# A change to a kernel

A Trainium2 kernel in raw Bass. Each change is traced through the code before it is run; then its result is given, and at the end why.

## The inputs

The reference program's inputs, by name, type and shape:

~~~text
L0_attn_x: float32 [2, 1024, 128]
L0_attn_Wq: float32 [128, 128]
L0_attn_bq: float32 [128]
L0_attn_Wk: float32 [128, 128]
L0_attn_bk: float32 [128]
L0_attn_Wv: float32 [128, 128]
L0_attn_bv: float32 [128]
L0_attn_Wo: float32 [128, 128]
L0_attn_bo: float32 [128]
L0_ffn_ln1_w: float32 [128]
L0_ffn_ln1_b: float32 [128]
L0_ffn_ln2_w: float32 [128]
L0_ffn_ln2_b: float32 [128]
L0_ffn_smha_sim: float32 [128, 8]
L0_ffn_smha_gates: float32 [8]
L0_ffn_q_proj: float32 [8, 128, 128]
L0_ffn_k_proj: float32 [8, 128, 128]
L0_ffn_v_proj: float32 [8, 128, 128]
L0_ffn_o_proj: float32 [8, 128, 128]
L0_ffn_moe_sim: float32 [128, 8]
L0_ffn_moe_gates: float32 [8]
L0_ffn_w1: float32 [8, 128, 128]
L0_ffn_w2: float32 [8, 128, 128]
~~~

## The kernel

This version passes the check below. Parts that the changes do not touch are left out, as marked.

~~~python
from contextlib import ExitStack
import concourse.bass as bass
from concourse import mybir
ALU = mybir.AluOpType
ACT = mybir.ActivationFunctionType
AX = mybir.AxisListType
F32 = mybir.dt.float32
F32R = mybir.dt.float32r
BF16 = mybir.dt.bfloat16
P = 128
EPS = 1e-5
MASKED = -3.0e38
def preln_layer(nc, x, Wq, bq, Wk, bk, Wv, bv, Wo, bo, ln1_w, ln1_b, ln2_w, ln2_b,
                smha_sim, smha_gates, q_proj, k_proj, v_proj, o_proj, moe_sim, moe_gates, w1, w2, out):
    NB, S, C = x.shape
    NH = 16
    D = C // NH
    NE = q_proj.shape[0]
    NT = S // P
    HALF = 512
    NHF = S // HALF
    TPH = HALF // P
    PT = NB * TPH
    assert C == P and NB == 2 and NE * C == 1024 and NT == 8
    GH = 4
    NG = NH // GH
# ... lines 27 to 47 stand in the diff
            return stack.enter_context(nc.sbuf_tensor(name, shape, dt))
        def sem(name):
            return ctx.enter_context(nc.semaphore(name))
        ps = ctx.enter_context(nc.psum_tensor("ps", [P, 8, 512], F32))
        psf = ps[:, :, :].rearrange("p a b -> p (a b)")
        ident = tensor("ident", [P, P], F32)
        identb = tensor("identb", [P, P], BF16)
        maskb = tensor("maskb", [P, P], BF16)
        spread = tensor("spread", [P, NE, P], BF16)
        before = tensor("before", [P, NE, NE], BF16)
        ones = tensor("ones", [P, P], F32)
# ... lines 59 to 61 left out
        bcol = tensor("bcol", [P, 4], F32)
        lncol = tensor("lncol", [P, 4], F32)
        bv_row = tensor("bv_row", [P, P], F32)
        bo_row = tensor("bo_row", [P, P], F32)
        gates = tensor("gates", [P, 2, NE], F32)
        sims = tensor("sims", [P, 4, NE], F32)
        simsq = tensor("simsq", [P, 2 * NE], F32)
        simn2 = tensor("simn2", [P, 2 * NE], F32)
        simrn = tensor("simrn", [P, 2 * NE], F32)
        wnat = tensor("wnat", [P, 4, P], F32)
        wT = tensor("wT", [P, 4, P], F32)
        X = tensor("X", [P, NB * NT, P], F32)
        U = tensor("U", [P, NB * NT, P], F32)
        nT = tensor("nT", [P, NB * S], F32)
# ... lines 76 to 78 left out
        powout = tensor("powout", [P, NB, 2, NT], F32)
        tmp8 = tensor("tmp8", [P, 4, NT], F32)
        sumq = tensor("sumq", [P, NB * NHF], F32)
        sumx = tensor("sumx", [P, NB], F32)
        cvec = tensor("cvec", [P, NB], F32)
        cvecb = tensor("cvecb", [P, NB, P], F32)
        row_add = tensor("row_add", [P, NB, P], F32)
        whi = tensor("whi", [P, NW, NE * C], F32R)
        wlo = tensor("wlo", [P, NW, NE * C], F32R)
        HT = tensor("HT", [P, NB * S], F32)
        wraw = tensor("wraw", [P, 2, NE * C], F32)
        SQ = wraw[:, 0, :]
        RP = tensor("RP", [P, NHF, PT, 3 * NE], BF16)
        RPT = tensor("RPT", [P, NHF, S], BF16)
        rw = tensor("rw", [P, NHF, PT, NE], F32)
        gt = tensor("gt", [P, NHF, 3, PT, NE], F32)
        cmp_ = wraw[:, 1, :].bitcast(BF16)[:, 0:2 * PT * NE * NE].rearrange("p (t i j e) -> p t i j e", t=2, i=PT, j=NE)
        g1 = tensor("g1", [P, 6, PT], F32)
# ... lines 97 to 103 stand in the diff
        vst = tensor("vst", [P, 2, NT, GH, 32], F32, early)
        tanhs = tensor("tanhs", [P, 4, 2, HALF], F32, early)
        hout = tensor("hout", [P, 2, HALF], F32, early)
        early.close()
        HS = tensor("HS", [P, NB * NT, P], F32)
        sring = tensor("sring", [P, 3, HALF], F32)
        shi = tensor("shi", [P, 3, HALF], F32R)
        slo = tensor("slo", [P, 3, HALF], F32R)
        qT = tensor("qT", [P, NB * NHF, HALF], F32)
        kT = tensor("kT", [P, NB * NHF, HALF], F32)
        vT = tensor("vT", [P, 2, HALF], F32)
        V = tensor("V", [P, NB * NT, P], F32)
        prob = tensor("prob", [P, 2, S], F32)
# ... lines 117 to 119 left out
        rwn = tensor("rwn", [P, NHF, PT, NE], F32)
        ahi = tensor("ahi", [P, NB * S], F32R)
        alo = tensor("alo", [P, NB * S], F32R)
        gel = tensor("gel", [P, 2, HALF], F32)
# ... lines 124 to 128 left out
        s_small = sem("small_loaded")
        s_const = sem("consts_made")
        s_id = sem("ident_made")
        s_pool = sem("pool_step")
        s_dve = sem("dve_step")
        s_powin = sem("pow_inputs")
        s_pow = sem("pow_results")
        s_xn = sem("xn_ready")
        s_job = sem("job_products")
# ... lines 138 to 148 stand in the diff
        s_tanh = sem("tanh_done")
        s_pair = sem("tanh_pairs_used")
        s_head = sem("heads_emptied")
        s_ht = [sem(f"heads_moved{u}") for u in range(2)]
        s_wraw = [sem(f"wraw_loaded{u}") for u in range(2)]
        s_wsplit = sem("weights_split")
        s_o1 = sem("out_proj_ready")
# ... lines 156 to 165 left out
        s_rpT = sem("rw_partsT")
        s_rpt = sem("rpt_ready")
        s_bc = sem("bcast_ready")
        s_s = sem("scaled_ready")
        s_shi = sem("scaled_hi")
        s_slo = sem("scaled_lo")
        s_mm = sem("steps_done")
# ... lines 173 to 178 stand in the diff
        s_rows = sem("logit_rows_ready")
        s_rowsc = sem("logit_rows_copied")
        s_rwn = sem("gates_over_rowsum")
        s_op2 = sem("oproj_second_ready")
        s_esc = sem("experts_scaled")
        s_pool2 = sem("pool_sums")
        s_qk = sem("qk_copied")
# ... lines 186 to 204 left out
        s_moe = sem("moe_copied")
        s_mtr = sem("moe_turned")
        s_fin = sem("fin_ready")
        s_out = [sem(f"out_stored{u}") for u in range(2)]
        SCORES = 3 + NHF * NG * NT * 2
        NS = NB * NHF * NE
        LAG = 3
# ... lines 212 to 218 stand in the diff
                  logits=10, exp=10, ranks=11, weights=12, rw=13, rpt=14)
        ring_jobs = []
        for m in range(NB * NHF):
            for e in range(NE):
                ring_jobs.append(("bc", m, e))
                if e == 3 and m:
                    ring_jobs.append(("v", m - 1, 0))
        RING = {j: n for n, j in enumerate(ring_jobs)}
# ... lines 227 to 229 left out
        LOGITS_T = (((7, 7), (5, 6)), ((0, 1), (5, 6)))
        LOGITS = ((7, 7), (2, 7))
        RW_TURNED = (7, 7, 2, 7)
        def op_bank(T, k):
            if T < PT:
# ... lines 235 to 238 left out
        def place(T):
            m = T // TPH
            return m % NB, m // NB * TPH + T % TPH
        def tile_of(b, i):
            return (i // TPH * NB + b) * TPH + i % TPH
        def score_bank(T):
            if T < PT:
# ... lines 246 to 252 left out
        def pt_until(T):
            return sum(1 for j in ptjobs if j[0] <= T)
        GR = 4 * NE
        def rows_of(c):
            return U[0:2 * GR, c * PT:(c + 1) * PT, :].rearrange("p i c -> p (i c)")
        def toks(c, b):
            return slice(c * S + b * HALF, c * S + (b + 1) * HALF)
        block = ctx.enter_context(nc.Block())
        @block.sync
        def _(sp):
            xv = x.rearrange("b (i p) c -> b p i c", p=P)
            for c in range(NHF):
                for b in range(NB):
                    m = c * NB + b
                    sp.dma_start(X[:, m * TPH:(m + 1) * TPH, :], xv[b, :, c * TPH:(c + 1) * TPH]).then_inc(s_x[c], 16)
                if c == 0:
                    for n, w in enumerate((Wq, Wk, Wv, Wo)):
                        sp.dma_start(wnat[:, n, :], w).then_inc(s_wnat, 16)
            def load_weight(n):
                if n >= 2:
                    sp.wait_ge(s_wsplit, n - 1)
                src = (q_proj, k_proj, v_proj, o_proj, w1, w2)[n]
                sp.dma_start(wraw[:, n % 2, :].rearrange("p (e n) -> p e n", e=NE),
# ... lines 276 to 306 stand in the diff
                sp.wait_ge(s_head, 2 + G + 1)
                half, g = divmod(G, NG)
                for j in range(GH):
                    for b in range(NB):
                        h = g * GH + j
                        sp.dma_start(HT[D * h:D * h + D, toks(half, b)],
                                     hout[32 * j + D * b:32 * j + D * b + D, G % 2, :]).then_inc(s_ht[G % 2], 16)
            ov = out.rearrange("b (i p) c -> b p i c", p=P)
            for m in range(NB * NHF):
                c, b = divmod(m, NB)
                sp.wait_ge(s_fin, m + 1)
                sp.dma_start(ov[b, :, c * TPH:(c + 1) * TPH, :],
                             fin[:, m * TPH:(m + 1) * TPH, :]).then_inc(s_out[m % 2], 16)
            for u in range(2):
                sp.wait_ge(s_out[u], 16 * NB * NHF // 2)
        @block.gpsimd
        def _(pool):
            pool.memset(ident[:, :], 0.0).then_inc(s_pool, 1)
            pool.memset(warm[:, :], 0.0).then_inc(s_const, 1)
# ... lines 326 to 329 left out
            pool.memset(ones[:, :], 1.0).then_inc(s_const, 1)
            pool.memset(start[:, 0:1], 0.0).then_inc(s_pair, 2)
            pool.memset(start[:, 1:2], 0.0).then_inc(s_head, 2)
            pool.memset(sims[:, 2:4, :], 0.0).then_inc(s_simz, 1)
# ... lines 334 to 337 left out
            pool.memset(identb[:, :], 0.0).then_inc(s_pool, 1)
            pool.memset(vst[:, 0, :, :, :], 0.0).then_inc(s_const, 1)
            pool.memset(vst[:, 1, :, :, :], 0.0).then_inc(s_const, 1)
            def power(n, o, i):
                pool.wait_ge(s_powin, n)
                pool.tensor_tensor(o, i, minus_half[:, 0:i.shape[1]], ALU.pow).then_inc(s_pow, 1)
            def flat(t, b):
# ... lines 345 to 350 stand in the diff
            pool.affine_select(out=maskb[:, :], in_=maskb[:, :], compare_op=ALU.is_ge, fill=MASKED,
                               base=0, pattern=[[-1, P]], channel_multiplier=1).then_inc(s_const, 1)
            pool.affine_select(out=before[:, :, :], in_=before[:, :, :], compare_op=ALU.is_gt, fill=0.0,
                               base=0, pattern=[[1, NE], [-1, NE]], channel_multiplier=0).then_inc(s_const, 1)
            for a in range(3):
                if a:
                    pool.wait_ge(s_pool, 6 + a)
                pool.affine_select(out=spread[:, :, :], in_=spread[:, :, :], compare_op=ALU.not_equal, fill=1.0,
                                   base=-NE * a, pattern=[[-1, NE], [0, P]], channel_multiplier=1)\
                    .then_inc(s_pool if a < 2 else s_const, 1)
            power(3, simrn[:, :], simn2[:, :])
            def residual(b):
                pool.wait_ge(s_y, b + 1)
                pool.wait_ge(s_o1, 4)
                for i in range(NT):
                    ins = pool.tensor_scalar(HS[:, b * NT + i, :], X[:, b * NT + i, :],
                                             powout[:, b, 0, i:i + 1], powin[:, b, 1, i:i + 1],
                                             ALU.mult, ALU.add)
                ins.then_inc(s_hs, 1)
            def direction(b, n):
                power(n, g1[:, 2 * b + 1, :], g1[:, 2 * b, :])
            def low(n):
# ... lines 373 to 375 left out
                pool.tensor_tensor(slo[:, n % 3, :], sring[:, n % 3, :], shi[:, n % 3, :].bitcast(F32),
                                   ALU.subtract).then_inc(s_slo, 1)
            def add_scaled(T):
                pool.wait_ge(s_esc, T + 1)
                t = eterm[:, T % 2]
                pool.tensor_tensor(t[:, 0:2, :], t[:, 0:2, :], t[:, 2:4, :], ALU.add).then_inc(s_pool2, 1)
                pool.wait_ge(s_pool2, 2 * T + 1)
                pool.tensor_tensor(t[:, 0, :], t[:, 0, :], t[:, 1, :], ALU.add).then_inc(s_pool2, 1)
                pool.wait_ge(s_pool2, 2 * T + 2)
                pool.wait_ge(s_acc, T + 1)
                pool.tensor_tensor(HS[:, T, :], HS[:, T, :], t[:, 0, :], ALU.add).then_inc(s_added, 1)
            def sum_residuals(b):
                pool.wait_ge(s_added, (b + 1) * NT)
                xb = X[:, b * NT:(b + 1) * NT, :]
                pool.tensor_tensor(xb, xb, HS[:, b * NT:(b + 1) * NT, :], ALU.add).then_inc(s_xh, 1)
            def n2_low(b):
                pool.wait_ge(s_n2hi, b + 1)
                sl = slice(b * S, (b + 1) * S)
                pool.tensor_tensor(alo[:, sl], nT[:, sl], ahi[:, sl].bitcast(F32), ALU.subtract).then_inc(s_n2lo, 1)
# ... lines 395 to 426 left out
        def _(act):
            act.dma_start(bcol[:, 0:1], bq.rearrange("(p a) -> p a", a=1)).then_inc(s_small, 16)
            act.dma_start(bcol[:, 1:2], bk.rearrange("(p a) -> p a", a=1)).then_inc(s_small, 16)
            act.dma_start(bcol[:, 2:3], bv.rearrange("(p a) -> p a", a=1)).then_inc(s_small, 16)
            for n, a in enumerate((ln1_w, ln1_b, ln2_w, ln2_b)):
                act.dma_start(lncol[:, n:n + 1], a.rearrange("(p a) -> p a", a=1)).then_inc(s_small, 16)
            for t, a in ((bv_row, bv), (bo_row, bo)):
                act.dma_start(t[:, :], a.rearrange("(a c) -> a c", a=1).to_broadcast([P, P])).then_inc(s_small, 16)
            for n, a in enumerate((smha_gates, moe_gates)):
                act.dma_start(gates[:, n, :], a.rearrange("(a c) -> a c", a=1).to_broadcast([P, NE]))\
                    .then_inc(s_small, 16)
            for n, a in enumerate((smha_sim, moe_sim)):
                act.dma_start(sims[:, n, :], a).then_inc(s_small, 16)
            act.wait_ge(s_const, 1)
            act.activation(warm[:, 1:2], warm[:, 0:1], ACT.Tanh).then_inc(s_tanh, 3)
            nq = 0
            for n, (what, b, h, e) in enumerate(JOBS):
                if e != "act":
                    continue
                act.wait_ge(s_job, n + 1)
                src = ps[:, n % 8, :]
                if what == "wT":
                    act.activation(wT[:, :, :].rearrange("p a b -> p (a b)"), src, ACT.Copy).then_inc(s_jact, 1)
                elif what == "xT":
                    act.activation(nT[:, toks(b, h)], src, ACT.Copy).then_inc(s_jact, 1)
                else:
# ... lines 453 to 456 left out
                    if nq == 0:
                        act.wait_ge(s_small, 16 * 13)
                    if nq >= 2:
                        act.wait_ge(s_rest, nq - 1)
                    if sign < 0 and c == 0:
                        act.wait_ge(s_sums, 1)
                    act.activation(q32[:, nq % 2, :], src, ACT.Identity, bias=bias, scale=sign)
                    act.activation(parts[:, t, 0, b, c * HALF:(c + 1) * HALF], src, ACT.Identity,
                                   bias=bias, scale=sign).then_inc(s_jact, 1)
# ... lines 466 to 491 left out
            def squares(part, b):
                act.wait_ge(s_nT, 2 * part + b)
                act.activation(SQ[:, 0:S], nT[:, b * S:(b + 1) * S], ACT.Square).then_inc(s_sq, 1)
            def n2_high(b):
                act.activation(ahi[:, b * S:(b + 1) * S], nT[:, b * S:(b + 1) * S], ACT.Copy).then_inc(s_n2hi, 1)
# ... lines 497 to 520 left out
            def attn_hi(q):
                act.wait_ge(s_av, 2 * q + 2)
                act.activation(ahi[:, q * HALF:(q + 1) * HALF], ps[:, HEADS, :], ACT.Copy).then_inc(s_ahi, 1)
# ... lines 524 to 546 left out
            def scale_experts(T):
# ... lines 548 to 552 left out
                for e in range(NE // 2):
                    ins = act.activation(eterm[:, T % 2, e, :], ps[:, op_bank(T, 1), e * P:(e + 1) * P], ACT.Copy,
                                         scale=rwn[:, b, i, NE // 2 + e:NE // 2 + e + 1])
                ins.then_inc(s_esc, 1)
# ... lines 557 to 582 left out
            for n in range(NS):
# ... lines 584 to 591 left out
                if n == MH["exp"]:
                    gate_exp(1, 1)
        @block.vector
        def _(dve):
            steps = [0]
            def link(ins):
                steps[0] += 1
                ins.then_inc(s_dve, 1)
                dve.wait_ge(s_dve, steps[0])
            def statistics(src, b):
                for i in range(NT):
                    last = dve.bn_stats(stats[:, b * NT + i, :], src[:, b * NT + i, :])
                link(last)
                for i in range(NT):
# ... lines 606 to 648 stand in the diff
                for b in range(NB):
                    n = JOB[("v", c, b)]
                    dve.wait_ge(s_job, n + 1)
                    for k in range(TPH):
                        last = dve.scalar_tensor_tensor(
                            out=VP[:, c * TPH + k, :, b * D:(b + 1) * D],
                            in0=ps[:, n % 8, k * P:(k + 1) * P].rearrange("p (h d) -> p h d", d=D),
                            scalar=0.5 if b == 0 else -0.5,
                            in1=cvecb[:, b, :].rearrange("p (h d) -> p h d", d=D), op0=ALU.mult, op1=ALU.add)
                    last.then_inc(s_jdve, 1)
            jd = emptied(JOB[("v", 1, 1)])[1]
            dve.wait_ge(s_jdve, jd)
            dve.wait_ge(s_const, 4)
            def stage_v(G):
                if G >= 2:
                    dve.wait_ge(s_pair, 2 + NT * (G - 1))
                g = G % NG
# ... lines 666 to 702 stand in the diff
                dve.tensor_tensor(wlo[:, n, :], wraw[:, n % 2, :], whi[:, n, :].bitcast(F32),
                                  ALU.subtract).then_inc(s_wsplit, 1)
            for n in range(NW):
                split_weight(n)
            def take_heads(G):
                if G >= 2:
                    dve.wait_ge(s_ht[G % 2], 16 * GH * NB * (G // 2))
                dve.wait_ge(s_pair, 2 + NT * (G + 1))
                dve.tensor_copy(hout[:, G % 2, :], ps[:, 6 + (G % 2 if G < NG else 0), :]).then_inc(s_head, 1)
                if G + 2 < NHF * NG:
                    stage_v(G + 2)
            def add_x1(c):
                for b in range(NB):
                    m = c * NB + b
                    dve.wait_ge(s_o1, m + 1)
                    xb = X[:, m * TPH:(m + 1) * TPH, :].rearrange("p a b -> p (a b)")
                    dve.tensor_tensor(xb, ps[:, OUT1[c][b], :], xb, ALU.add).then_inc(s_x1, 1)
            def x1_statistics(b):
                dve.wait_ge(s_x1, NB * (b + 1))
                m_, v_ = statistics(X, b)
                link(dve.tensor_scalar(powin[:, b, 0, :], v_, EPS, None, ALU.add))
                link(dve.reciprocal(tmp8[:, 0, :], powin[:, b, 0, :]))
                link(dve.tensor_tensor(tmp8[:, 1, :], tmp8[:, 0, :], v_, ALU.mult))
                dve.tensor_scalar(powin[:, b, 1, :], tmp8[:, 1, :], EPS, None, ALU.add).then_inc(s_powin, 1)
            def x1_norms(b):
                dve.wait_ge(s_pow, 4 + 2 * b)
                link(dve.tensor_tensor(tmp8[:, 2 + b, :], powout[:, b, 0, :], powout[:, b, 1, :], ALU.mult))
                dve.scalar_tensor_tensor(out=powin[:, b, 1, :], in0=mv[:, b * NT:(b + 1) * NT, 0], scalar=-1.0,
                                         in1=powout[:, b, 0, :], op0=ALU.mult, op1=ALU.mult).then_inc(s_y, 1)
                normalise(b, tmp8[:, 2 + b, :], s_u)
            def normed_early(b):
                dve.wait_ge(s_uT, b + 1)
                dve.tensor_scalar(nT[:, toks(0, b)], ps[:, 7, :], lncol[:, 0:1], lncol[:, 1:2],
                                  ALU.mult, ALU.add).then_inc(s_nTe, 1)
                dve.wait_ge(s_nTe, b + 1)
                sl = toks(0, b)
                dve.tensor_tensor(SQ[:, sl], nT[:, sl], nT[:, sl], ALU.mult).then_inc(s_sqe, 1)
# ... lines 740 to 747 left out
            def gate_norm(part, b):
                dve.wait_ge(s_log, 2 * part + b + 1)
                L = ps[:, LOGITS[part][b], :].rearrange("p (i e) -> p i e", e=2 * GR)
                dve.tensor_scalar(g1[:, 2 * b, :], L[:, :, GR], 1e-24, None, ALU.max).then_inc(s_powin, 1)
            def gate_logits(part, b, npow):
                lg, gr, ex = gt[:, b, 0, :, :], gt[:, b, 1, :, :], gt[:, b, 2, :, :]
                L = ps[:, LOGITS[part][b], :].rearrange("p (i e) -> p i e", e=2 * GR)[:, :, part * NE:(part + 1) * NE]
                dve.wait_ge(s_pow, npow)
                link(dve.tensor_tensor(lg, L, wide(g1[:, 2 * b + 1, :]), ALU.mult))
                link(dve.tensor_tensor(lg, lg, gates[:, part:part + 1, :].to_broadcast(full), ALU.subtract))
                link(dve.tensor_scalar(gr, lg, 0.0, None, ALU.max))
                link(dve.tensor_reduce(g1[:, 4, :], gr, AX.X, ALU.max))
                dve.tensor_tensor(ex, gr, wide(g1[:, 4, :]), ALU.subtract).then_inc(s_gex, 1)
                others = lg.unsqueeze(2).to_broadcast([P, NT, NE, NE])
                own = lg.unsqueeze(3).to_broadcast([P, NT, NE, NE])
                dve.tensor_tensor(cmp_[:, 0], others, own, ALU.is_gt)
                link(dve.tensor_tensor(cmp_[:, 1], others, own, ALU.is_equal))
            def gate_ranks(b):
                lg, gr, ss = gt[:, b, 0, :, :], gt[:, b, 1, :, :], g1[:, 5, :]
                link(dve.tensor_tensor(cmp_[:, 1], cmp_[:, 1],
                                       before[:, :, :].unsqueeze(1).to_broadcast([P, NT, NE, NE]), ALU.mult))
                link(dve.tensor_tensor(cmp_[:, 0], cmp_[:, 0], cmp_[:, 1], ALU.add))
                link(dve.tensor_reduce(lg, cmp_[:, 0], AX.X, ALU.add))
                link(dve.tensor_scalar(ss, g1[:, 4, :], 0.0, None, ALU.is_le))
                link(dve.scalar_tensor_tensor(out=lg, in0=lg, scalar=2.0, in1=wide(ss), op0=ALU.is_lt, op1=ALU.mult))
                link(dve.scalar_tensor_tensor(out=lg, in0=gr, scalar=0.0, in1=lg, op0=ALU.is_gt, op1=ALU.max))
            def gate_weights(part, b):
                lg, ex, ss = gt[:, b, 0, :, :], gt[:, b, 2, :, :], g1[:, 5, :]
                dve.wait_ge(s_gexo, 2 * part + b + 1)
                link(dve.tensor_tensor(ex, ex, lg, ALU.mult))
                link(dve.tensor_reduce(ss, ex, AX.X, ALU.add))
                link(dve.reciprocal(ss, ss))
                r = rw[:, b, :, :]
                link(dve.tensor_tensor(r, ex, wide(ss), ALU.mult))
                rp = RP[:, b, :, :]
                link(dve.tensor_copy(rp[:, :, 0:NE], r))
                link(dve.tensor_tensor(lg, r, rp[:, :, 0:NE], ALU.subtract))
                link(dve.tensor_copy(rp[:, :, NE:2 * NE], lg))
                dve.tensor_tensor(rp[:, :, 2 * NE:3 * NE], lg, rp[:, :, NE:2 * NE], ALU.subtract).then_inc(s_rp, 1)
            def rpt_copy(n, b):
                dve.wait_ge(s_rpT, n)
                dve.tensor_copy(RPT[0:3 * NE, b, :], ps[0:3 * NE, RW_TURNED[n - 1], :].bitcast(BF16))\
# ... lines 790 to 795 stand in the diff
            x1_norms(0)
            for b in range(NB):
                normed_early(b)
            take_heads(5)
            for b in range(NB):
                copy_rows(0, 0, b)
            gate_norm(0, 0)
# ... lines 803 to 809 left out
            def maxima(T):
# ... lines 811 to 813 left out
                link(dve.tensor_reduce(mx[:, 0, T:T + 1], psf[:, col:col + (i + 1) * P], AX.X, ALU.max))
                dve.tensor_scalar(mx[:, 1, T:T + 1], mx[:, 0, T:T + 1], -SMAX_SCALE, None,
                                  ALU.mult).then_inc(s_nb, 1)
            def attn_low(q):
                dve.wait_ge(s_ahi, q + 1)
                sl = slice(q * HALF, (q + 1) * HALF)
                dve.tensor_tensor(alo[:, sl], ps[:, HEADS, :], ahi[:, sl].bitcast(F32),
                                  ALU.subtract).then_inc(s_alo, 1)
# ... lines 822 to 826 left out
            for r, (kind, m, e) in enumerate(ring_jobs):
# ... lines 828 to 837 left out
                dve.tensor_tensor(sring[:, n % 3, :], ps[:, RING0 + r % 2, :], nT[:, toks(b, hf)],
                                  ALU.mult).then_inc(s_s, 1)
# ... lines 840 to 865 left out
            dve.tensor_copy(V[:, m * TPH:(m + 1) * TPH, :].rearrange("p a b -> p (a b)"), ps[:, 2, :]).then_inc(s_v, 1)
            def gates_over_rowsum(b):
                dve.wait_ge(s_exp, (b + 1) * NT)
                own = rowsum[:, b * NT:(b + 1) * NT]
                link(dve.reciprocal(own, own))
                dve.tensor_tensor(rwn[:, b], rw[:, b], own.unsqueeze(2).to_broadcast([P, NT, NE]),
                                  ALU.mult).then_inc(s_rwn, 1)
                dve.wait_ge(s_rwn, b + 1)
            def add_experts(T):
                dve.wait_ge(s_op, T + 2)
                for e in range(NE // 2):
                    for t in (T, T + 1):
# ... lines 878 to 880 left out
                        ins = dve.scalar_tensor_tensor(out=HS[:, t, :], in0=ps[:, op_bank(t, 0), e * P:(e + 1) * P],
                                                       scalar=rwn[:, b, i, e:e + 1], in1=HS[:, t, :],
                                                       op0=ALU.mult, op1=ALU.add)
                        if e < NE // 2 - 1:
                            ins.then_inc(s_dve, 1)
                            steps[0] += 1
                        else:
                            ins.then_inc(s_acc, 1)
            def second_statistics(b):
                dve.wait_ge(s_added, (b + 1) * NT)
                m_, v_ = statistics(HS, b)
                dve.tensor_scalar(powin[:, b, 0, :], v_, EPS, None, ALU.add).then_inc(s_powin, 1)
            def second_norm(b, npow):
                dve.wait_ge(s_pow, npow)
# ... lines 895 to 927 left out
            def moe_out(m):
                dve.wait_ge(s_mtr, m + 1)
                dve.wait_ge(s_xh, m // NHF + 1)
                dve.tensor_tensor(fin[:, m * TPH:(m + 1) * TPH, :].rearrange("p a b -> p (a b)"), ps[:, 7, :],
                                  X[:, m * TPH:(m + 1) * TPH, :].rearrange("p a b -> p (a b)"),
                                  ALU.add).then_inc(s_fin, 1)
            for n in range(NS):
# ... lines 935 to 939 left out
                dve.tensor_tensor(sring[:, (NS + n) % 3, :], ps[:, 2 + n % 2, :], gel[:, n % 2, :],
                                  ALU.mult).then_inc(s_s, 1)
# ... lines 942 to 960 left out
            moe_end(NB * NHF - 1)
            moe_out(NB * NHF - 1)
        @block.tensor
        def _(pe):
# ... lines 965 to 969 left out
            for n, (what, b, h, e) in enumerate(JOBS):
                if n >= 8:
                    eng, cnt = emptied(n - 8)
                    pe.wait_ge(s_jact if eng == "act" else s_jdve, cnt)
                bank = ps[:, n % 8, :]
                if what == "wT":
                    pe.wait_ge(s_wnat, 64)
# ... lines 977 to 1004 stand in the diff
            pe.wait_ge(s_jdve, sum(1 for j in JOBS if j[3] == "dve"))
            def scores(i, slot, kc, pair):
                for j in range(2):
                    h = 2 * pair + j
                    col = (i % 3) * 1024 + j * 512
                    last = pe.matmul(psf[:, col:col + 512], ops_k[:, slot, h, kc * P:(kc + 1) * P],
                                     ops_q[:, slot, h, :], start=True, stop=True)
                last.then_inc(s_score, 1)
            def heads(k, slot, bank):
                kc = k % NT
                for j in range(GH):
                    last = pe.matmul(ps[32 * j:32 * j + 32, bank, :], vst[:, slot, kc, j, :],
                                     tanhs[:, (2 * k + j // 2) % 4, j % 2, :], start=(kc == 0), stop=(kc == NT - 1))
                last.then_inc(s_pair, 1)
            with pe.Fori(0, NG // 2) as gg:
                def loop_heads(k):
                    u = k // NT
                    if k % NT == 0:
                        pe.wait_ge(s_head, 2 * gg + (u + 1))
                    pe.wait_ge(s_tanh, 32 * gg + (3 + 2 * k + 2))
                    heads(k, u, 6 + u)
# ... lines 1026 to 1032 stand in the diff
                        elif i >= 3:
                            pe.wait_ge(s_tanh, 32 * gg + (i + 1))
                        scores(i, u, k % NT, i % 2)
                    if k % NT == 1:
                        pe.wait_ge(s_vst, 2 * gg + (u + 1))
                    if k:
                        loop_heads(k - 1)
                loop_heads(2 * NT - 1)
            def out_one(c, b):
                for i in range(TPH):
                    t0 = (c * NB + b) * HALF + i * P
                    last = pe.matmul(ps[:, OUT1[c][b], i * P:(i + 1) * P], HT[:, t0:t0 + P], wT[:, 3, :],
                                     start=True, stop=True)
                last.then_inc(s_o1, 1)
            def turn_u(part, c, b):
                pe.wait_ge(s_u, 2 * part + c + 1)
                for i in range(TPH):
                    last = pe.transpose(ps[:, TURNED[part][c][b], i * P:(i + 1) * P],
                                        U[:, c * PT + b * TPH + i, :], ident[:, :])
                last.then_inc(s_uT, 1)
            def logit_rows(part, c, b):
                bank = LOGITS_T[part][c][b]
                pe.matmul(ps[0:GR, bank, :], sims[:, :, :].rearrange("p a b -> p (a b)"), nT[:, toks(c, b)],
                          start=True, stop=True)
                pe.matmul(ps[GR:2 * GR, bank, :], ones[:, 0:GR], SQ[:, b * HALF:(b + 1) * HALF],
                          start=True, stop=True).then_inc(s_rows, 1)
            def logits(part, c):
                pe.wait_ge(s_rowsc, 2 * (2 * part + c) + 2)
                for i in range(PT):
# ... lines 1062 to 1064 left out
            def turn_rw(n, c):
                pe.wait_ge(s_rp, n)
                for i in range(PT):
                    last = pe.transpose(ps[0:3 * NE, RW_TURNED[n - 1], :].bitcast(BF16)[:, i * P:(i + 1) * P],
                                        RP[:, c, i, :], identb[:, :])
                last.then_inc(s_rpT, 1)
            def late_heads(k):
                if k == 0:
                    pe.wait_ge(s_head, 2 + NG - 1)
                elif k % NT == 0:
                    pe.wait_ge(s_head, 2 + NG + k // NT)
                pe.wait_ge(s_tanh, 64 + 3 + 2 * k + 2)
                heads(k, k // NT % 2, 6)
# ... lines 1078 to 1084 stand in the diff
                    elif i >= 3:
                        pe.wait_ge(s_tanh, 64 + i + 1)
                    scores(i, G % 2, k % NT, i % 2)
                if k % NT == 1:
# ... lines 1089 to 1096 stand in the diff
                if k == AH["out"][1]:
                    pe.wait_ge(s_x1, 1)
                    out_one(0, 1)
                if k == AH["turn"][0]:
                    turn_u(0, 0, 0)
                if k == AH["turn"][1]:
                    pe.wait_ge(s_nTe, 1)
                    turn_u(0, 0, 1)
                if k == AH["rows"][0]:
# ... lines 1106 to 1108 left out
                if k == AH["rows"][1]:
                    pe.wait_ge(s_rowsc, 1)
                    logit_rows(0, 0, 1)
                if k == AH["tokens"]:
                    logits(0, 0)
                if k == AH["rw"]:
                    pe.wait_ge(s_const, 8)
                    turn_rw(1, 0)
            late_heads(NG * NT - 1)
            pe.wait_ge(s_tanh, SCORES)
            def broadcast(n, b, hf, e, bank):
                last = pe.matmul(ps[:, bank, :], spread[:, e, :], RPT[:, b, hf * HALF:(hf + 1) * HALF],
                                 start=True, stop=True)
                last.then_inc(s_bc, 1)
            def qk(T):
# ... lines 1124 to 1127 left out
                elif T == PT:
# ... lines 1129 to 1187 left out
            for n in range(NS):
# ... lines 1189 to 1196 left out
                for k, w in enumerate((WQ, WK, WV)):
# ... lines 1198 to 1202 left out
                    sl = slice(e * C, (e + 1) * C)
# ... lines 1204 to 1208 left out
                if n == CH["out"]:
                    pe.wait_ge(s_head, 2 + NHF * NG)
                    for u in range(2):
                        pe.wait_ge(s_ht[u], 16 * GH * NB * NG)
# ... lines 1213 to 1235 left out
            def oproj(T):
                if T == 0:
                    pe.wait_ge(s_v, NB * NHF)
                    pe.wait_ge(s_qk, 2 * NB * NHF)
# ... lines 1240 to 1242 left out
                for k, t in ((0, T), (0, T + 1), (1, T), (1, T + 1)):
# ... lines 1244 to 1250 left out
                    sl = slice(k * 512, (k + 1) * 512)
# ... lines 1252 to 1265 left out
            pe.wait_ge(s_acc, PT)
            pe.wait_ge(s_esc, PT)
# ... lines 1268 to 1279 left out
            def first_layer(n):
# ... lines 1281 to 1286 left out
                sl = slice(e * C, (e + 1) * C)
                three_pass(ps[:, n % 2, :], whi[:, W1, sl], wlo[:, W1, sl], ahi[:, toks(b, hf)],
                           alo[:, toks(b, hf)], True, True).then_inc(s_int, 1)
# ... lines 1290 to 1297 left out
            def second_layer(n):
# ... lines 1299 to 1303 left out
                sl = slice(e * C, (e + 1) * C)
# ... lines 1305 to 1359 left out
~~~

## The check

Each version is built for the chip and then run in the instruction-level simulator with its race detector on. The run must end, and the outputs must be finite and agree with the reference within bounds. A version can fail by a data race, a semaphore race, a deadlock, NaN or inf, wrong values, a read of memory that it has not written, or a refusal by the build. The simulator fills memory that was never written with NaN and refuses most reads of bytes that still belong to an earlier tile.

## Change 1, to the kernel above

~~~diff
--- before.py
+++ after.py
@@ -27,21 +27,21 @@
     R = NB * D
     SMAX_SCALE = float(C) ** -0.5
     Q_, K_ = 0, 1
-    BLOCKS = [3, 3, 2]
-    OP_DMAS = 2 * len(BLOCKS)
+    PAIRS = [(0, 0), (0, 1), (0, 2), (1, 0), (1, 1), (1, 2), (2, 0), (2, 1)]
+    OP_DMAS = 2 * len(PAIRS)
     NW = 6
     WQ, WK, WV, WO, W1, W2 = range(NW)
-    JOBS = [("wT", 0, 0, "act"), ("xT", 0, 0, "dve"), ("xT", 0, 1, "act")]
+    JOBS = [("wT", 0, 0, "act"), ("xT", 0, 0, "act"), ("xT", 0, 1, "act")]
     JOBS += [(w, 0, b, "act") for w in "qk" for b in range(NB)]
-    JOBS += [("xT", 1, 0, "dve"), ("xT", 1, 1, "act")]
-    JOBS += [(w, 1, b, "act") for w in "qk" for b in range(NB)]
+    JOBS += [("xT", 1, 0, "act"), ("xT", 1, 1, "act")]
+    JOBS += [(w, 1, b, "act") for w in "kq" for b in range(NB)]
     JOBS += [("v", c, b, "dve") for c in range(NHF) for b in range(NB)]
-    JOBS += [("sums", 0, 0, "dve"), ("rows", 0, 0, "dve")]
     JOB = {j[:3]: n for n, j in enumerate(JOBS)}
     NJ = len(JOBS)
     def emptied(n):
         e = JOBS[n][3]
         return e, sum(1 for j in JOBS[:n + 1] if j[3] == e)
+    SPLITS = [(Q_, 0, 0), (Q_, 0, 1), (K_, 0, 0), (K_, 0, 1), (K_, 1, 0), (K_, 1, 1), (Q_, 1, 0), (Q_, 1, 1)]
     qk_parts = nc.dram_tensor("qk_parts", [2, 3, P, NB, S], BF16, kind="Internal").ap()
     with ExitStack() as ctx:
         def tensor(name, shape, dt, stack=ctx):
@@ -97,7 +97,7 @@
         early = ExitStack()
         parts = tensor("parts", [P, 2, 3, NB, S], BF16, early)
         q32 = tensor("q32", [P, 2, HALF], F32, early)
-        rest = tensor("rest", [P, HALF], F32, early)
+        rest = tensor("rest", [P, 2, HALF], F32, early)
         ops_k = tensor("ops_k", [P, 2, GH, S], BF16, early)
         ops_q = tensor("ops_q", [P, 2, GH, HALF], BF16, early)
         VP = tensor("VP", [P, NT, NH, R], F32, early)
@@ -138,11 +138,13 @@
         s_jact = sem("job_emptied_by_act")
         s_jdve = sem("job_emptied_by_dve")
         s_rest = sem("qk_rest_taken")
+        s_mid = sem("qk_middle_taken")
         s_split = sem("qk_split")
         s_sums = sem("sums_inputs")
         s_cvec = sem("cvec_ready")
         s_gtan = sem("gates_tanh")
-        s_qd = sem("parts_in_dram")
+        s_kd = sem("k_parts_in_dram")
+        s_qd = [sem(f"q_parts{c}_in_dram") for c in range(NHF)]
         s_ops = [sem(f"ops_loaded{u}") for u in range(2)]
         s_vst = sem("v_staged")
         s_score = sem("scores_ready")
@@ -173,6 +175,10 @@
         s_qksum = sem("qk_sums")
         s_rptz = sem("rpt_cleared")
         s_added = sem("experts_added")
+        s_sumd = sem("batch_sums_ready")
+        s_cvt = sem("batch_sums_taken")
+        s_addrow = sem("added_rows_ready")
+        s_rowadd = sem("added_rows_taken")
         s_simz = sem("sims_cleared")
         s_nTe = sem("part0_n1_ready")
         s_sqe = sem("part0_sq_ready")
@@ -212,7 +218,7 @@
         MOE_SUM = (4, 4, 5, 4)
         MOE_OUT = (19, 23, 29)
         OPROJ_AT = (9, 10, 11, 12)
-        AH = dict(out=(6, 8), turn=(14, 16), rows=(18, 20), tokens=22, exp=26, rw=29)
+        AH = dict(sums=1, add=3, out=(6, 8), turn=(14, 16), rows=(18, 20), tokens=22, exp=26, rw=29)
         CH = dict(out=3, x1=5, stats=6, power=7, norms=9, turn=9, normed=11, squares=11, rows=12, copy=13,
                   tokens=13, norm=14, direction=14, logits=15, exp=15, weights=15, rw=15, rpt=15, residual=24)
         MH = dict(norms=1, turn=2, normed=3, squares=4, rows=5, copy=6, tokens=7, norm=8, direction=8,
@@ -276,31 +282,35 @@
                              src.rearrange("e c n -> c e n")).then_inc(s_wraw[n % 2], 16)
             load_weight(0)
             load_weight(1)
-            sp.wait_ge(s_split, 4 * NB)
-            for g in range(NG):
-                rows = slice(32 * g, 32 * g + 32)
-                for t in (Q_, K_):
-                    sp.dma_start(qk_parts[t, :, rows].rearrange("a r b s -> r a (b s)"),
-                                 parts[rows, t].rearrange("r a b s -> r a (b s)")).then_inc(s_qd, 16)
+            def write_parts(n):
+                t, c, b = SPLITS[n]
+                sl = slice(c * HALF, (c + 1) * HALF)
+                sp.wait_ge(s_split, n + 1)
+                sp.dma_start(qk_parts[t, :, :, b, sl].rearrange("a r s -> r a s"), parts[:, t, :, b, sl])\
+                    .then_inc(s_kd if t == K_ else s_qd[c], 16)
+            for n in range(6):
+                write_parts(n)
             def load_group(G):
                 half, g = divmod(G, NG)
                 if G >= 2:
                     sp.wait_ge(s_score, 16 * (G - 1))
-                for i, nj in enumerate(BLOCKS):
-                    r0 = sum(BLOCKS[:i]) * R
-                    own = qk_parts[:, :, 32 * g:32 * g + 32].rearrange("t a (h d) b s -> t a h (d b) s", d=D)
-                    for j in range(nj):
-                        rows = slice(r0 + j * R, r0 + (j + 1) * R)
-                        sp.dma_start(ops_q[rows, G % 2, :, :],
-                                     own[Q_, i, :, :, half * HALF:(half + 1) * HALF].rearrange("h r s -> r h s"))\
+                own = qk_parts[:, :, 32 * g:32 * g + 32].rearrange("t a (h d) b s -> t a (d b) h s", d=D)
+                def load(ops, t, sl):
+                    for r, pair in enumerate(PAIRS):
+                        sp.dma_start(ops[r * R:(r + 1) * R, G % 2, :, :], own[t, pair[t], :, :, sl])\
                             .then_inc(s_ops[G % 2], 16)
-                        sp.dma_start(ops_k[rows, G % 2, :, :], own[K_, j].rearrange("h r s -> r h s"))\
-                            .then_inc(s_ops[G % 2], 16)
-            sp.wait_ge(s_qd, 2 * 16 * NG)
+                load(ops_q, Q_, slice(half * HALF, (half + 1) * HALF))
+                if G == 0:
+                    sp.wait_ge(s_kd, 16 * 4)
+                load(ops_k, K_, slice(0, S))
+            sp.wait_ge(s_qd[0], 16 * 2)
             load_group(0)
             load_group(1)
             for n in range(2, NW):
                 load_weight(n)
+            write_parts(6)
+            write_parts(7)
+            sp.wait_ge(s_qd[1], 16 * 2)
             for G in range(NHF * NG):
                 if G + 2 < NHF * NG:
                     load_group(G + 2)
@@ -345,6 +355,13 @@
                 return t[:, b].rearrange("p a i -> p (a i)")
             for b in range(NB):
                 power(b + 1, powout[:, b, 0, :], powin[:, b, 0, :])
+            def low_part(nq):
+                t, c, b = SPLITS[nq]
+                dst = parts[:, t, :, b, c * HALF:(c + 1) * HALF]
+                pool.wait_ge(s_mid, nq + 1)
+                pool.tensor_tensor(dst[:, 2, :], rest[:, nq % 2, :], dst[:, 1, :], ALU.subtract).then_inc(s_split, 1)
+            for n in range(len(SPLITS)):
+                low_part(n)
             pool.wait_ge(s_pool, 6)
             pool.affine_select(out=identb[:, :], in_=identb[:, :], compare_op=ALU.not_equal, fill=1.0,
                                base=0, pattern=[[-1, P]], channel_multiplier=1).then_inc(s_const, 1)
@@ -606,43 +623,39 @@
                     last = dve.bn_aggr(mv[:, b * NT + i, :], stats[:, b * NT + i, :])
                 link(last)
                 return mv[:, b * NT:(b + 1) * NT, 0], mv[:, b * NT:(b + 1) * NT, 1]
+            dve.wait_ge(s_small, 16 * 13)
+            dve.tensor_scalar(bcol[:, 3:4], bcol[:, 1:2], -1.0, None, ALU.mult).then_inc(s_sums, 1)
             for b in range(NHF):
                 dve.wait_ge(s_x[b], 32)
                 m_, v_ = statistics(X, b)
                 dve.tensor_scalar(powin[:, b, 0, :], v_, EPS, None, ALU.add).then_inc(s_powin, 1)
-            def normalise(b, r, sem_):
-                for i in range(NT):
+            def normalise(b, r, sem_, only=None):
+                for i in range(PT) if only is None else range(only * TPH, (only + 1) * TPH):
                     last = dve.tensor_scalar(U[:, b * NT + i, :], X[:, b * NT + i, :], mv[:, b * NT + i, 0:1],
                                              r[:, i:i + 1], ALU.subtract, ALU.mult)
                 last.then_inc(sem_, 1)
             def empty(n, fn):
                 dve.wait_ge(s_job, n + 1)
                 fn(ps[:, n % 8, :]).then_inc(s_jdve, 1)
-            def split_rest(nq, t, c, b):
+            def split_rest(nq):
+                t, c, b = SPLITS[nq]
                 dst = parts[:, t, :, b, c * HALF:(c + 1) * HALF]
                 n = JOB[("qk"[t], c, b)]
                 dve.wait_ge(s_jact, emptied(n)[1])
-                if nq:
-                    dve.wait_ge(s_split, nq)
-                ins = dve.tensor_tensor(rest[:, :], q32[:, nq % 2, :], dst[:, 0, :], ALU.subtract)
+                if nq >= 2:
+                    dve.wait_ge(s_split, nq - 1)
+                ins = dve.tensor_tensor(rest[:, nq % 2, :], q32[:, nq % 2, :], dst[:, 0, :], ALU.subtract)
                 ins.then_inc(s_rest, 1)
                 dve.wait_ge(s_rest, nq + 1)
-                link(dve.tensor_copy(dst[:, 1, :], rest[:, :]))
-                dve.tensor_tensor(dst[:, 2, :], rest[:, :], dst[:, 1, :], ALU.subtract).then_inc(s_split, 1)
+                dve.tensor_copy(dst[:, 1, :], rest[:, nq % 2, :]).then_inc(s_mid, 1)
             dve.wait_ge(s_pow, 1)
-            normalise(0, powout[:, 0, 0, :], s_xn)
-            empty(JOB[("xT", 0, 0)], lambda src: dve.tensor_copy(nT[:, toks(0, 0)], src))
+            for b in range(NB):
+                normalise(0, powout[:, 0, 0, :], s_xn, b)
             dve.wait_ge(s_pow, 2)
-            normalise(1, powout[:, 1, 0, :], s_xn)
-            dve.wait_ge(s_small, 16 * 13)
-            dve.tensor_scalar(bcol[:, 3:4], bcol[:, 1:2], -1.0, None, ALU.mult).then_inc(s_sums, 1)
-            split_rest(0, Q_, 0, 0)
-            split_rest(1, Q_, 0, 1)
-            empty(JOB[("xT", 1, 0)], lambda src: dve.tensor_copy(nT[:, toks(1, 0)], src))
-            split_rest(2, K_, 0, 0)
-            split_rest(3, K_, 0, 1)
-            for n, (t, h) in enumerate(((Q_, 0), (Q_, 1), (K_, 0), (K_, 1))):
-                split_rest(4 + n, t, 1, h)
+            for b in range(NB):
+                normalise(1, powout[:, 1, 0, :], s_xn, b)
+            for n in range(6):
+                split_rest(n)
             link(dve.tensor_scalar(cvecb[:, 0, :], bv_row[:, :], 0.5, None, ALU.mult))
             link(dve.tensor_scalar(cvecb[:, 1, :], bv_row[:, :], -0.5, None, ALU.mult))
             for c in range(NHF):
@@ -666,37 +679,38 @@
                 dve.tensor_copy(vst[:, G % 2, :, :, 0:R], VP[:, :, g * GH:(g + 1) * GH, :]).then_inc(s_vst, 1)
             stage_v(0)
             stage_v(1)
+            split_rest(6)
+            split_rest(7)
             link(dve.tensor_tensor(simsq[:, :], sims[:, 0:2, :].rearrange("p a b -> p (a b)"),
                                    sims[:, 0:2, :].rearrange("p a b -> p (a b)"), ALU.mult))
             dve.wait_ge(s_jact, emptied(JOB[("xT", 1, 1)])[1])
             link(dve.tensor_reduce(sumq[:, :], nT[:, :].rearrange("p (m s) -> p m s", s=HALF), AX.X, ALU.add))
             dve.tensor_tensor(sumx[:, :], sumq[:, 0:NB], sumq[:, NB:2 * NB], ALU.add).then_inc(s_sums, 1)
-            n = JOB[("sums", 0, 0)]
-            dve.wait_ge(s_job, n + 1)
-            dve.tensor_scalar(simn2[:, :], ps[:, n % 8, 0:2 * NE], 1e-24, None, ALU.max).then_inc(s_powin, 1)
-            dve.tensor_scalar(cvec[:, :], ps[:, n % 8, 2 * NE:2 * NE + NB], 0.5, None, ALU.mult).then_inc(s_jdve, 1)
-            dve.wait_ge(s_jdve, emptied(n)[1])
-            link(dve.tensor_scalar(tmp8[:, 0, 0:1], bcol[:, 2:3], 0.5 * S, None, ALU.mult))
-            link(dve.tensor_tensor(cvec[:, :], cvec[:, :], tmp8[:, 0, 0:1].to_broadcast([P, NB]), ALU.add))
-            for b in range(NB):
-                last = dve.tensor_scalar(cvecb[:, b, :], ones[:, :], cvec[:, b:b + 1], None, ALU.mult)
-            last.then_inc(s_cvec, 1)
-            n = JOB[("rows", 0, 0)]
-            dve.wait_ge(s_job, n + 1)
-            for b in range(NB):
-                last = dve.tensor_tensor(row_add[:, b, :], ps[:, n % 8, b * P:(b + 1) * P], bo_row[:, :], ALU.add)
-            last.then_inc(s_jdve, 1)
-            dve.wait_ge(s_jdve, emptied(n)[1])
-            for m in range(NB * NHF):
-                b = m % NB
-                xb = X[:, m * TPH:(m + 1) * TPH, :]
-                last = dve.tensor_tensor(xb, xb, row_add[:, b:b + 1, :].to_broadcast([P, TPH, P]), ALU.add)
-            link(last)
+            def batch_sums():
+                dve.wait_ge(s_sumd, 1)
+                dve.tensor_scalar(simn2[:, :], ps[:, 7, 0:2 * NE], 1e-24, None, ALU.max).then_inc(s_powin, 1)
+                link(dve.tensor_scalar(cvec[:, :], ps[:, 7, 2 * NE:2 * NE + NB], 0.5, None, ALU.mult))
+                link(dve.tensor_scalar(tmp8[:, 0, 0:1], bcol[:, 2:3], 0.5 * S, None, ALU.mult))
+                link(dve.tensor_tensor(cvec[:, :], cvec[:, :], tmp8[:, 0, 0:1].to_broadcast([P, NB]), ALU.add))
+                for b in range(NB):
+                    last = dve.tensor_scalar(cvecb[:, b, :], ones[:, :], cvec[:, b:b + 1], None, ALU.mult)
+                last.then_inc(s_cvec, 1)
+            def add_rows():
+                dve.wait_ge(s_addrow, 1)
+                for b in range(NB):
+                    last = dve.tensor_tensor(row_add[:, b, :], ps[:, 7, b * P:(b + 1) * P], bo_row[:, :], ALU.add)
+                last.then_inc(s_rowadd, 1)
+                dve.wait_ge(s_rowadd, 1)
+                for m in range(NB * NHF):
+                    b = m % NB
+                    xb = X[:, m * TPH:(m + 1) * TPH, :]
+                    last = dve.tensor_tensor(xb, xb, row_add[:, b:b + 1, :].to_broadcast([P, TPH, P]), ALU.add)
+                link(last)
+                dve.wait_ge(s_pow, 3)
+                link(dve.tensor_tensor(sims[:, 0:2, :].rearrange("p a b -> p (a b)"),
+                                       sims[:, 0:2, :].rearrange("p a b -> p (a b)"), simrn[:, :], ALU.mult))
             dve.wait_ge(s_gtan, 1)
             link(dve.tensor_scalar(gates[:, :, :], gates[:, :, :], 0.5, 0.5, ALU.mult, ALU.add))
-            dve.wait_ge(s_pow, 3)
-            link(dve.tensor_tensor(sims[:, 0:2, :].rearrange("p a b -> p (a b)"),
-                                   sims[:, 0:2, :].rearrange("p a b -> p (a b)"), simrn[:, :], ALU.mult))
             def split_weight(n):
                 dve.wait_ge(s_wraw[n % 2], 16 * (n // 2 + 1))
                 link(dve.tensor_copy(whi[:, n, :], wraw[:, n % 2, :]))
@@ -790,6 +804,8 @@
                     .then_inc(s_rpt, 1)
             for G in range(NG):
                 take_heads(G)
+            batch_sums()
+            add_rows()
             add_x1(0)
             take_heads(4)
             x1_statistics(0)
@@ -977,28 +993,16 @@
                     for k in range(4):
                         last = pe.transpose(bank[:, k * P:(k + 1) * P], wnat[:, k, :], ident[:, :])
                 elif what == "xT":
-                    pe.wait_ge(s_xn, b + 1)
+                    pe.wait_ge(s_xn, 2 * b + h + 1)
                     for k in range(TPH):
                         last = pe.transpose(bank[:, k * P:(k + 1) * P], U[:, b * NT + h * TPH + k, :], ident[:, :])
                 elif what in "qk":
-                    if h == 0 and what == "q":
-                        pe.wait_ge(s_jact, emptied(JOB[("xT", b, 1)])[1])
-                        pe.wait_ge(s_jdve, emptied(JOB[("xT", b, 0)])[1])
+                    pe.wait_ge(s_jact, emptied(JOB[("xT", b, h)])[1])
                     last = pe.matmul(bank, wT[:, "qk".index(what), :], nT[:, toks(b, h)], start=True, stop=True)
                 elif what == "v":
                     for k in range(TPH):
                         t0 = (b * NB + h) * HALF + k * P
                         last = pe.matmul(bank[:, k * P:(k + 1) * P], nT[:, t0:t0 + P], wT[:, 2, :],
-                                         start=True, stop=True)
-                elif what == "sums":
-                    pe.wait_ge(s_sums, 2)
-                    pe.wait_ge(s_const, 2)
-                    pe.matmul(bank[:, 0:2 * NE], ones[:, :], simsq[:, :], start=True, stop=True)
-                    last = pe.matmul(bank[:, 2 * NE:2 * NE + NB], wT[:, 2, :], sumx[:, :], start=True, stop=True)
-                else:
-                    pe.wait_ge(s_cvec, 1)
-                    for k in range(NB):
-                        last = pe.matmul(bank[:, k * P:(k + 1) * P], cvecb[:, k, :], wT[:, 3, :],
                                          start=True, stop=True)
                 last.then_inc(s_job, 1)
             pe.wait_ge(s_jact, sum(1 for j in JOBS if j[3] == "act"))
@@ -1026,7 +1030,7 @@
                 for k in range(2 * NT):
                     u = k // NT
                     if k % NT == 0:
-                        pe.wait_ge(s_ops[u], 256 * gg + 256)
+                        pe.wait_ge(s_ops[u], 16 * OP_DMAS * gg + 16 * OP_DMAS)
                     for i in (2 * k, 2 * k + 1):
                         if i == 0:
                             pe.wait_ge(s_tanh, 32 * gg + 3)
@@ -1078,7 +1082,7 @@
             for k in range(NG * NT):
                 G = NG + k // NT
                 if k % NT == 0:
-                    pe.wait_ge(s_ops[G % 2], 256 * (G // 2 + 1))
+                    pe.wait_ge(s_ops[G % 2], 16 * OP_DMAS * (G // 2 + 1))
                 for i in (2 * k, 2 * k + 1):
                     if i == 0:
                         pe.wait_ge(s_tanh, 64 + 3)
@@ -1089,8 +1093,21 @@
                     pe.wait_ge(s_vst, G + 1)
                 if k:
                     late_heads(k - 1)
+                if k == AH["sums"]:
+                    pe.wait_ge(s_head, 2 + NG)
+                    pe.wait_ge(s_sums, 2)
+                    pe.wait_ge(s_const, 2)
+                    pe.matmul(ps[:, 7, 0:2 * NE], ones[:, :], simsq[:, :], start=True, stop=True)
+                    pe.matmul(ps[:, 7, 2 * NE:2 * NE + NB], wT[:, 2, :], sumx[:, :],
+                              start=True, stop=True).then_inc(s_sumd, 1)
+                if k == AH["add"]:
+                    pe.wait_ge(s_cvec, 1)
+                    for b in range(NB):
+                        last = pe.matmul(ps[:, 7, b * P:(b + 1) * P], cvecb[:, b, :], wT[:, 3, :],
+                                         start=True, stop=True)
+                    last.then_inc(s_addrow, 1)
                 if k == AH["out"][0]:
-                    pe.wait_ge(s_head, 2 + NG)
+                    pe.wait_ge(s_rowadd, 1)
                     for u in range(2):
                         pe.wait_ge(s_ht[u], 16 * GH * NB * 2)
                     out_one(0, 0)
~~~

### Trace

1. The hunks in diff order.
 - Constants: `PAIRS` replaces `BLOCKS`; `JOBS` is reordered (all xT on ACT, k before q in half 1, sums and rows removed); `SPLITS` is added.
 - `rest` gets two slots.
 - New semaphores: `s_mid`, `s_kd`, two `s_qd`, `s_sumd`, `s_cvt`, `s_addrow`, `s_rowadd`. `AH` gains sums and add.
 - SP: `write_parts`, and new forms of `load_group`.
 - Pool: eight `low_part` calls.
 - DVE: `bcol` first, `normalise` in halves, `split_rest` reshaped, `batch_sums` and `add_rows` moved after four `take_heads`.
 - PE: xT and qk waits, sums and add on bank 7 in the late loop, `s_ops` counts.

2. Job numbering. Jobs 0 to 12 are wT, xT00, xT01, q00, q01, k00, k01, xT10, xT11, k10, k11, q10, q11, all on ACT. Jobs 13 to 16 are v, on DVE. Totals are 13 for `s_jact` and 4 for `s_jdve`, and both PE totals and `jd` are computed from `JOBS`. Job 13 uses bank 5 and waits for job 5 to be emptied; job 16 uses bank 0 and waits for job 8. No count is left at an old value in the printed lines.

3. Does each xT read finished U? `normalise(b, ..., only)` writes tiles `only*TPH` to `only*TPH+3` and increments `s_xn`; PE waits for `2*b + h + 1` and reads `U[:, b*NT + h*TPH + k]`. For (1,1) that is 4, the last increment. Without `only`, `range(PT)` has 8 trips, equal to NT. For q00 the PE waits for `s_jact` 2, after the nT copy of xT00; k10 waits for 8. The v jobs come later on the PE than every such wait.

4. Does ACT's nq order match `SPLITS`? The q/k jobs run q00, q01, k00, k01, k10, k11, q10, q11, which are the eight entries of `SPLITS`. ACT at nq=7 waits for `s_rest` 6. DVE makes six increments in `for n in range(6)`, before it waits on v jobs, so ACT and PE can finish q11 and v. `split_rest(6)` then needs `s_jact` 12 and `s_split` 5. No cycle.

5. The three-engine split. DVE writes `rest[:, nq % 2]`, waits for `s_rest`, copies to `dst[:, 1]` and increments `s_mid`. Pool waits for `s_mid >= nq+1`, reads both and writes `dst[:, 2]`. At nq=2 DVE waits for `s_split` 1, so Pool has finished with slot 0; at nq=7 it waits for 6, covering nq=5. Pool touches SBUF only, so the bar on GpSimd in PSUM does not apply. `dst[:, 2]` is complete at `s_split`, while parts 0 and 1 are ordered through `s_jact` and `s_mid`.

6. Pool now stands in `low_part(6)` and `(7)` before building maskb, before, spread and identb. Does DVE need any of those first? It waits for `s_const` 4 before `stage_v(0)`. The printed increments ahead of `low_part` are warm, ones and two vst memsets: four. The PE's wait for 8 sits at k=29. Powers 1 and 2 precede `low_part`, and `s_xn` depends only on those. This closes.

7. SP writes. `write_parts(n)` has both sides [P, 3, HALF]. Splits 2 to 5 are the four K writes, so `s_kd` reaches 64, the value waited for; splits 0 and 1 give `s_qd[0]` 32; splits 6 and 7 give `s_qd[1]` 32. Each wait asks for the full count, which the Trainium skill's DMA page names as the only value that means all data landed. Groups 0 to 3 read Q columns 0:512, disjoint from the late writes to 512:1024. Group 4 is loaded after the `s_qd[1]` wait.

8. SP progress. `load_weight(2)` to `(5)` precede `write_parts(6)` and need `s_wsplit` 1 to 4. DVE performs `split_rest(6)` and `(7)` before `split_weight`, and neither waits on SP's later writes. `load_group(2)` follows `s_qd[1]`; the PE loop has groups 0 and 1 already.

9. Operand layout. Strides of d and b are NB*S and S, so `(d b)` merges into 16 rows. Source [16, 4, s] meets `ops[r*16:(r+1)*16, G%2, :, :]`. The old placement gave row block (i, j) to Q part i and K part j over [3,3,2]; `PAIRS` lists (0,0) to (2,1) in that order. DMAs per group: 8+8=16, so `16 * OP_DMAS` is 256, the former literal.

10. `bcol[:, 3:4]` now comes after `s_small` 208, from 13 DMAs: 3+4+2+2+2. Its `s_sums` increment is first and sumx's is second, both on DVE. ACT waits for 1, PE for 2.

11. Bank 7 in the late loop. Scores use banks 0 to 5 and late heads bank 6. Heads G=3 last used bank 7. At k=1 PE waits for `s_head` 6: two seeds plus four `take_heads`, all before `batch_sums`. Do those depend on late PE work? `take_heads(3)` needs `s_pair` 34, reached in the loop, and its `stage_v(5)` also needs 34. The `s_vst` 5 wait at k=1 comes from `take_heads(2)`. PE is not held.

12. At k=3 PE overwrites bank 7 columns 0:256 after `s_cvec`. Both DVE reads of the sums precede it: the `cvec` read is linked, and the simn2 read stands in front of it on DVE's strict FIFO, with several linked instructions between. At k=6 `s_rowadd` 1 precedes `out_one(0, 0)`, and its increment is on the last reader of bank 7. Matmuls sharing the bank use disjoint columns and each is complete in one instruction, so clearing bits loses no partial sum.

13. `power(3)`: `s_powin` is 2 after the statistics, 3 in `batch_sums`. Pool reaches it after the constants; DVE waits for `s_pow` 3 in `add_rows`, then scales sims. Printed use of sims on the PE starts at k=18, behind DVE's later n1 work. `x1_norms` at 4+2b keeps its numbering. X gets row_add before `add_x1(0)`.

14. Space and aliasing. `rest` grows by 2048 bytes. Early tensors printed sum to 94208 bytes and lasting ones to about 111000, near 205300 against about 208 KiB; left-out lines cannot be added, though they are unchanged. Late tensors that the first ring steps write (sring, shi, slo, offsets 8192 to 26624) fall on parts and q32, both long finished; hout moves to 90112 to 94208, away from them. ACT and DVE are ordered after Pool's last read of rest by `s_split`, the DMA, `s_ops` and the PE.

15. No fault was found. The riskiest new access is the PE's rewrite of bank 7 at k=3 and k=6 under DVE's readers, closed by `s_cvec` and `pe.wait_ge(s_rowadd, 1)`. Remaining doubt lies in left-out ACT and Pool lines. The forecast is that the check passes.

Verdict before the run: it passes the check (chance of passing: 83 in 100).

### Result

The version passed the check.

## Why change 1 passed

A near version read memory that it had not written, or went out of bounds:

~~~text
RuntimeError: Attempt to read data for sbuf tensor nT (id: 28) accessed memory that's uninitialized
~~~

From that version to this one:

~~~diff
--- before.py
+++ after.py
@@ -998,6 +998,5 @@
                         last = pe.transpose(bank[:, k * P:(k + 1) * P], U[:, b * NT + h * TPH + k, :], ident[:, :])
                 elif what in "qk":
-                    if what == "q":
-                        pe.wait_ge(s_jact, emptied(JOB[("xT", b, h)])[1])
+                    pe.wait_ge(s_jact, emptied(JOB[("xT", b, h)])[1])
                     last = pe.matmul(bank, wT[:, "qk".index(what), :], nT[:, toks(b, h)], start=True, stop=True)
                 elif what == "v":
~~~

The likeliest place to break is the reordered half 1 of `JOBS`. Half 0 still runs q before k, but half 1 now runs `for w in "kq"`, so k10 (job 9) is the first reader of `nT[:, toks(1, 0)]`. ACT writes those columns when it empties xT10 (job 7), which makes `s_jact` 8.

The passing line `pe.wait_ge(s_jact, emptied(JOB[("xT", b, h)])[1])` now runs for every q and k job, so k10 waits for 8 and k11 for 9.

The near version put that wait under `if what == "q"`. k10 then had only the bank wait of `n >= 8`, which is `emptied(1)`, a count of 2; k11 had a count of 3. The PE could therefore read `nT` before ACT had copied it. The message, uninitialized data of `nT`, fits this. It names no instruction, so k10 as the reader is likely, not shown. In half 0 the same guard does no harm: q00 and q01 come first on the PE and wait for 2 and 3 before k00 and k01.

The deciding rule comes from the code and the message: the first reader of a buffer on another engine needs a wait that covers the write, its own or an earlier one on its engine. The skill's overview likewise says the engines synchronize only through semaphores.

On a chip. No chip run of this version is shown, and a pass in the simulator leaves that open.

The trace in hindsight. Step 3 decided it: it gave q00 a wait for 2 and "k10 waits for 8", and both recount right. It did not stress that k10 is now the first reader in half 1, and step 15 ranked bank 7 as riskiest instead.

Step 14 is false in "lasting ones to about 111000": the printed lasting tensors come to 108800 bytes, which with the 94208 early bytes makes 203008, not "near 205300".

The build and run settle that the space fits. They also show no fault in the simulator from the left-out ACT and Pool lines that step 15 doubted. Step 14's total could not be completed, because left-out tensors are missing.

To carry over. When a job list is reordered, find for each buffer range the job that now reads it first on the other engine, and check that the wait on the writer runs for that job rather than only for the kind of job that used to come first.
